# A change to a kernel

A Trainium2 kernel in raw Bass. Each change is traced through the code before it is run; then its result is given, and at the end why.

## The inputs

From the reference program:

~~~python
kernel_name = 'mk_adj_preln_d4_adj_r2_2770e9'
~~~

The reference program's inputs, by name, type and shape:

~~~text
x: float32 [16, 512, 128]
adj: float32 [512, 512]
L0_gnn_alpha_train: float32 [512]
L0_gnn_w: float32 [128, 128]
L0_gnn_d: float32 [128]
L0_gnn_fc_in_w: float32 [128, 128]
L0_gnn_fc_in_b: float32 [128]
L1_gnn_W1: float32 [128, 128]
L1_gnn_b1: float32 [128]
L1_gnn_W2: float32 [128, 128]
L1_gnn_b2: float32 [128]
L2_gnn_W1: float32 [256, 128]
L2_gnn_b1: float32 [256]
L2_gnn_g1: float32 [256]
L2_gnn_be1: float32 [256]
L2_gnn_W2: float32 [128, 256]
L2_gnn_b2: float32 [128]
L2_gnn_g2: float32 [128]
L2_gnn_be2: float32 [128]
L3_gnn_Wg0: float32 [128, 128]
L3_gnn_bg0: float32 [128]
L3_gnn_Wg1: float32 [128, 128]
L3_gnn_bg1: float32 [128]
L3_gnn_Wih: float32 [4, 512, 128]
L3_gnn_Whh: float32 [4, 512, 128]
L3_gnn_bih: float32 [4, 512]
L3_gnn_bhh: float32 [4, 512]
~~~

## The kernel

This version passes the check below. Parts that the changes do not touch are left out, as marked.

~~~python
from contextlib import ExitStack, contextmanager
import numpy as np
import concourse.bass as bass
from concourse import mybir
F32 = mybir.dt.float32
U32 = mybir.dt.uint32
ALU = mybir.AluOpType
ACT = mybir.ActivationFunctionType
AX = mybir.AxisListType
ds = bass.ds
P = 128
NB = 16
N = 512
KB = N // P
D = 128
# ... lines 16 to 20 left out
NEWTON = 8
BIG = 1e30
FAR = -10.0
TOL = 8.0 * 2.0 ** -24
# ... lines 25 to 52 stand in the diff
    return (0, 2, 3) if k == 0 else (0, 2, 1, 3)
def gates_upto(k):
    return 0 if k == 0 else 4 * k - 1
def gates_before(p):
    return sum(NB // nbt // 2 * gates_upto(q) for q, nbt, _ in LSTM_PLAN if q < p)
def parts_before(p):
    return sum(NB // nbt // 2 * 4 * (q - 1) for q, nbt, _ in LSTM_PLAN if q < p)
# ... lines 60 to 68 left out
def _pack(name, n):
    COLS[name] = (sum(c for _, c in COLS.values()), n)
# ... lines 71 to 73 left out
NCOLS = sum(c for _, c in COLS.values())
class Chain:
    def __init__(self, eng, sem):
        self.eng, self.sem, self.n = eng, sem, 0
    def go(self, ins):
        ins.then_inc(self.sem, 1)
        self.n += 1
# ... lines 81 to 86 stand in the diff
    def restart(self):
        self.wait()
        self.eng.sem_clear(self.sem)
        self.n = 0
    @contextmanager
    def loop(self, count):
        self.restart()
        with self.eng.Fori(0, count) as i:
            yield i
            self.restart()
def build(nc, t, out):
    with ExitStack() as ctx:
        def sb(name, shape, dt=F32):
            return ctx.enter_context(nc.sbuf_tensor(name, shape, dt))
        def sem(name):
            return ctx.enter_context(nc.semaphore(name))
        X = sb("X", [P, NB, KB, D])
# ... lines 104 to 107 left out
        WK = sb("WK", [P, 2 * KB, N])
        A = WK[:, 0:KB, :]
        below = WK[:, KB:2 * KB, :]
        adjT = sb("adjT", [P, KB, N])
        ahT = sb("ahT", [P, KB, N])
        eye = sb("eye", [P, KB, N + 1])
        LT = sb("LT", [P, KB, N])
        V = sb("V", [P, KB, N])
# ... lines 116 to 118 left out
        ones = sb("ones", [P, P])
# ... lines 120 to 126 left out
        sm = sb("sm", [P, 64, 4])
        stat = sb("stat", [P, 2, NB, 6])
        lnst = sb("lnst", [P, NB * KB, 6])
        lnmv = sb("lnmv", [P, NB * KB, 2])
# ... lines 131 to 143 stand in the diff
        erow = sb("erow", [P, N + 1])
        srow = sb("srow", [P, N + 1])
        rsrow = sb("rsrow", [P, N])
        bn = sb("bn", [P, 16])
        ps = ctx.enter_context(nc.psum_tensor("ps", [P, 8, 512], F32))
        Hf = H[:, :, :, :].rearrange("p b k d -> p (b k d)")
        def big(base, k):
            return base[:, k * KB * N:(k + 1) * KB * N].rearrange("p (k n) -> p k n", k=KB)
        DO, RR, TT, LE = (big(Hf, k) for k in range(4))
# ... lines 153 to 161 stand in the diff
        def lstm_buf(k, n):
            return Hf[:, k * N:(k + n) * N].rearrange("p (s n) -> p s n", s=n)
        gates = [lstm_buf(0, 4), lstm_buf(4, 4)]
        cell, ctanh, hid, ig = (lstm_buf(8 + 2 * k, 2) for k in range(4))
        B0 = A.rearrange("p k (b d) -> p (k b d)", d=D).rearrange("p (b k d) -> p b k d", b=4, k=KB)
# ... lines 167 to 170 left out
        def r_row(k):
            return (urow, qrow)[k // 4][0:1, (k % 4) * D:(k % 4 + 1) * D]
# ... lines 173 to 177 left out
        ident = same[:, 0, :]
        WihT = V[:, :, :]
        WhhT = QT[:, :, :]
        names = ("loaded", "lstm_loaded", "stored", "dchain", "achain", "pchain",
                 "ones_ready",
                 "pre_row", "pre_sqrt_in", "pre_sqrt_out", "pre_diag", "pre_row2",
# ... lines 184 to 193 stand in the diff
                 "wy_ps", "wy_sb", "w_ps", "w_sb", "back_ps", "back_done", "ut_ps", "ut_sb",
                 "agg_ps", "agg_sb", "h1_ps", "h1_sb", "o_ps", "o_sb", "l1_ps", "l1_done",
                 "c_agg_ps", "c_agg_sb", "c_y_ps", "c_y_seen", "bn1_in", "bn1_out",
# ... lines 197 to 202 left out
        S = {n: sem(n) for n in names}
        gate_ps = [sem(f"gate_ps{s}") for s in range(2)]
        gate_sb = [sem(f"gate_sb{s}") for s in range(2)]
        cell_ready = [sem(f"cell_ready{s}") for s in range(2)]
        cell_tanh = [sem(f"cell_tanh{s}") for s in range(2)]
        hid_ready = [sem(f"hid_ready{s}") for s in range(2)]
# ... lines 209 to 225 left out
        LOADS = 12
        block = ctx.enter_context(nc.Block())
        @block.sync
        def _(sp):
            for dst, src in ((A, t["adj"]), (adjT[:], t["adjT"]), (eye[:], t["eye"]), (below, t["below"]),
                             (cols[:], t["cols"]), (wts[:, 0:11, :], t["wts"]), (rows[:], t["rows"]),
                             (same[:], t["same"]), (middle[:], t["middle"])):
                sp.dma_start(dst, src).then_inc(S["loaded"], 16)
            for q in range(3):
                a, b = (0, 6, 11, 16)[q], (0, 6, 11, 16)[q + 1]
                sp.dma_start(X[:, a:b], t["x"][:, a:b]).then_inc(S["loaded"], 16)
# ... lines 237 to 239 left out
            for b in range(0, NB, 4):
                sp.wait_ge(S["out_ready"], b + 4)
                sp.dma_start(out[:, b:b + 4], X[:, b:b + 4]).then_inc(S["stored"], 16)
            sp.wait_ge(S["stored"], 16 * 4)
        @block.tensor
        def _(pe):
            mm = nc.tensor.matmul
            def turn(dst, src):
                return nc.tensor.transpose(dst, src, ident)
            pe.wait_ge(S["loaded"], 16 * LOADS)
# ... lines 250 to 253 left out
            for k in range(2):
                pe.wait_ge(S["pre_diag"], k + 1)
                mm(ps[:, 1 + k, :], ones[:], (qrow, urow)[k][:], start=True, stop=True).then_inc(S["pre_row2"], 1)
            pe.wait_ge(S["pre_diag"], 3)
            mm(ps[:, 3, :], ones[:], qrow[:], start=True, stop=True).then_inc(S["pre_row2"], 1)
            pe.wait_ge(S["m2_in"], 1)
            mm(ps[:, 4, 0:D], W["wT"], urow[:, 0:D], start=True, stop=True).then_inc(S["m2_ps"], 1)
# ... lines 261 to 294 left out
            def euler_tile(t):
# ... lines 296 to 301 left out
                if k is None:
                    pe.wait_ge(S["x0_ready"], 4 * g + j + 1)
                    for nb in range(KB):
                        m = turn(ps[:, bank, nb * P:(nb + 1) * P], B0[:, j, nb, :])
# ... lines 306 to 308 left out
                if k < EULER:
                    for mb in range(KB):
                        mm(ps[:, bank, :], LT[:, mb, j * P:(j + 1) * P], state(k + 1)[:, :, mb, :],
                           start=(mb == 0), stop=False, skip_group_check=True)
                if k == 0:
                    mm(ps[:, bank, :], ident, w_of[EULER % 2][:, j, :].unsqueeze(1).broadcast_to([P, 4, D]),
                       start=False, stop=False, skip_group_check=True)
                for q in range(4):
                    m = mm(ps[:, bank, q * D:(q + 1) * D], x0T[:, q, j * P:(j + 1) * P],
# ... lines 318 to 379 stand in the diff
                    mm(ps[:, c, :], ones[:], DG_[:, c, :], start=True, stop=True).then_inc(S["row_ready"], 1)
                if lv == 0:
                    for u in range(EULER):
# ... lines 383 to 430 left out
            for q in reversed(range(KB)):
# ... lines 432 to 442 left out
                mm(ps[:, 5, :], MM[:, 3, c], urow[:], start=True, stop=True).then_inc(S["w_ps"], 1)
# ... lines 444 to 543 left out
            for p, nbt, nw in LSTM_PLAN:
                turns = NB // nbt // 2
                M = nbt * nw
# ... lines 547 to 549 left out
                for i in range(turns):
                    for k in range(p):
                        n = i * p + (base + k)
                        done = i * gates_upto(p) + (gates_before(p) + gates_upto(k))
                        for s in range(2):
                            if done > 0:
                                pe.wait_ge(gate_sb[s], done)
# ... lines 557 to 567 left out
            with pe.Fori(0, NB // 2) as i:
                for s in range(2):
                    pe.wait_ge(S["st4"], 2 * i + s + 1)
                    for nb in range(KB):
                        m = turn(ps[:, 4 * s, nb * P:(nb + 1) * P], HS[:, s, nb * P:(nb + 1) * P])
# ... lines 573 to 575 left out
        def _(pool):
            def stage(staged, used):
                with pool.Fori(0, NB // 2) as i:
                    for s in range(2):
                        nc.gpsimd.tensor_copy(HS[:, s, :].rearrange("p (k d) -> p k d", k=KB),
                                              H[:, ds(i * 2 + s, 1), :, :].rearrange("p o k d -> p (o k) d"))\
                            .then_inc(staged, 1)
                    pool.wait_ge(used, i * 2 + 2)
# ... lines 584 to 601 stand in the diff
                for nb in range(KB):
                    pool.wait_ge(S["eu_sb"], (g + 1) * TILES - KB + nb + 1)
                    xb = X[:, 4 * g:4 * g + 4, nb, :]
                    g_.tensor_tensor(xb, xb, B1[:, :, nb, :], ALU.add).then_inc(S["x_added"], 1)
# ... lines 606 to 620 left out
        def _(act):
            fn = nc.scalar.activation
            def ln_root(k):
                act.wait_ge(S["ln_in"], 2 * k + 1)
                fn(lnc[:, 1, :], lnc[:, 0, :], ACT.Sqrt).then_inc(S["ln_root"], 1)
            def ln(k):
                ln_root(k)
                act.wait_ge(S["ln_in"], 2 * k + 2)
                for b in range(NB):
                    for nb in range(KB):
                        c = b * KB + nb
                        m = fn(H[:, b, nb, :], X[:, b, nb, :], ACT.Relu, bias=lnc[:, 3, c:c + 1],
                               scale=lnc[:, 2, c:c + 1])
                    m.then_inc(S["ln_out"], 1)
            act.wait_ge(S["loaded"], 16 * LOADS)
            fn(al[:], wcol["alpha"], ACT.Sigmoid).then_inc(S["alpha_sig"], 1)
            act.wait_ge(S["pre_sqrt_in"], 1)
            fn(sm[:, 2:4, :], sm[:, 0:2, :], ACT.Sqrt).then_inc(S["pre_sqrt_out"], 1)
            ln_root(0)
            def table_fill():
# ... lines 641 to 643 left out
                fn(ST[:, 0, D:D + 1], wcol["fcb"], ACT.Copy).then_inc(S["table_sb"], 1)
# ... lines 645 to 650 left out
            def table_out():
# ... lines 652 to 654 left out
                fn(qrow[0:1, :], ps[0:1, 7, :], ACT.Copy).then_inc(S["table_sb"], 1)
            def w_evict(u):
                act.wait_ge(S["w_tile_ps"], u + 1)
                fn(w_of[u % 2], ps[:, 4 + u % 2, :].rearrange("p (k d) -> p k d", k=KB), ACT.Copy).then_inc(S["w_tile_sb"], 1)
            def euler_input(g):
                if g == 0:
                    act.wait_ge(S["ln_in"], 2)
                for q in range(4):
                    for nb in range(KB):
                        c = (4 * g + q) * KB + nb
                        m = fn(B0[:, q, nb, :], X[:, 4 * g + q, nb, :], ACT.Relu, bias=lnc[:, 3, c:c + 1],
                               scale=lnc[:, 2, c:c + 1])
                    m.then_inc(S["x0_ready"], 1)
            def euler_evict(t):
# ... lines 669 to 672 left out
                if k is None:
                    fn(x0T[:, j, :], ps[:, 4 + t % 4, :], ACT.Copy).then_inc(S["eu_sb"], 1)
                    return
                if k == EULER and j == 0 and g > 0:
# ... lines 677 to 707 stand in the diff
                for i in range(NEWTON):
                    act.wait_ge(S["disc_ready"], lv * (NEWTON + 1) + i + 1)
                    fn(small("root"), small("disc"), ACT.Sqrt).then_inc(S["sqrt_ready"], 1)
# ... lines 711 to 724 left out
                fn(small("root"), small("disc"), ACT.Sqrt).then_inc(S["sqrt_ready"], 1)
                act.wait_ge(S["vt_ps"], lv + 1)
                fn(TT[:, :, 0:w], ps[:, 0:4, 0:w], ACT.Copy).then_inc(S["vt_sb"], 1)
# ... lines 728 to 736 left out
            fn(U[:, :, :], ps[:, 0:4, :], ACT.Copy).then_inc(S["z_ready"], 1)
            act.wait_ge(S["x_added"], 4 * KB)
            with act.Fori(0, LOCAL) as l:
                act.wait_ge(S["y_ps"], l + 1)
                fn(XT_[:, 0:2, :], ps[:, 5:7, :], ACT.Copy).then_inc(S["y_sb"], 1)
            for n in range(KB):
                act.wait_ge(S["vtr_ps"], n + 1)
                fn(VTs, ps[:, 7, :], ACT.Copy).then_inc(S["vtr_sb"], 1)
                act.wait_ge(S["wy_ps"], n + 1)
                fn(urow[:], ps[:, 4, :], ACT.Copy).then_inc(S["wy_sb"], 1)
                act.wait_ge(S["w_ps"], n + 1)
                fn(qrow[:], ps[:, 5, :], ACT.Copy).then_inc(S["w_sb"], 1)
            act.wait_ge(S["ut_ps"], 1)
            fn(UT[:, :, :], ps[:, 0:4, :], ACT.Copy).then_inc(S["ut_sb"], 1)
            ln(1)
            with act.Fori(0, NB // 2) as i:
                for s in range(2):
                    act.wait_ge(S["agg_ps"], i * 2 + s + 1)
                    fn(AG[:, s, :], ps[:, 4 * s, :], ACT.Copy).then_inc(S["agg_sb"], 1)
                for s in range(2):
                    act.wait_ge(S["h1_ps"], i * 2 + s + 1)
                    fn(HR[:, s, :], ps[:, 4 * s + 1, :], ACT.Relu, bias=wcol["b1"]).then_inc(S["h1_sb"], 1)
# ... lines 759 to 765 left out
            fn(bn[:, 4:6], bn[:, 2:4], ACT.Sqrt).then_inc(S["bn1_root"], 1)
            act.wait_ge(S["bn1_in"], 2)
            with act.Fori(0, NB // 2) as i:
                for s in range(2):
                    act.wait_ge(S["d_y_ps"], i * 2 + s + 1)
                    for h in range(2):
                        fn(RL[:, 2 * s + h, :], ps[:, 4 * s + h, :], ACT.Relu, bias=bn[:, 8 + h:9 + h],
                           scale=bn[:, 6 + h:7 + h]).then_inc(S["d_r_sb"], 1)
            act.wait_ge(S["bn2_in"], 1)
            fn(bn[:, 2:3], bn[:, 1:2], ACT.Sqrt).then_inc(S["bn2_root"], 1)
            act.wait_ge(S["bn2_in"], 2)
            with act.Fori(0, NB // 2) as i:
                for s in range(2):
                    fn(RL[:, s, :], H[:, ds(i * 2 + s, 1), :, :].rearrange("p o k d -> p (o k d)"), ACT.Identity,
                       bias=bn[:, 5:6], scale=bn[:, 4:5]).then_inc(S["e_sb"], 1)
                act.wait_ge(S["e_ps"], i * 2 + 2)
            ln(3)
            with act.Fori(0, NB // 2) as i:
                for s in range(2):
                    act.wait_ge(S["g_agg_ps"], i * 2 + s + 1)
                    fn(RL[:, s, :], ps[:, 4 * s, :], ACT.Copy).then_inc(S["g_agg_sb"], 1)
# ... lines 787 to 789 left out
                for s in range(2):
                    act.wait_ge(S["g_agg2_ps"], i * 2 + s + 1)
                    fn(RL[:, 2 + s, :], ps[:, 4 * s + 2, :], ACT.Copy).then_inc(S["g_agg2_sb"], 1)
# ... lines 793 to 798 left out
            for p, nbt, nw in LSTM_PLAN:
                turns, M = NB // nbt // 2, nbt * nw
                for i in range(turns):
                    for k in range(p):
                        n = i * p + (base + k)
                        done = i * gates_upto(p) + (gates_before(p) + gates_upto(k))
                        for s in range(2):
                            for j, q in enumerate(gate_order(k)):
                                act.wait_ge(gate_ps[s], done + (j + 1))
                                if k == 0 and q == 3:
                                    act.wait_ge(hid_ready[s], n)
                                fn(gates[s][:, q, 0:M], ps[:, 4 * s + q, 0:M], ACT.Tanh if q == 2 else ACT.Sigmoid,
                                   bias=lbias[:, 4 * (p - 1) + q:4 * (p - 1) + q + 1]).then_inc(gate_sb[s], 1)
# ... lines 812 to 815 left out
        def _(dve):
            v = nc.vector
            ch = Chain(dve, S["dchain"])
            go, step = ch.go, ch.step
            tt, ts_, stt = v.tensor_tensor, v.tensor_scalar, v.scalar_tensor_tensor
            def ttr(out, a, b, acc, scale=1.0, init=0.0):
                return v.tensor_tensor_reduce(out=out, in0=a, in1=b, scale=scale, scalar=init, op0=ALU.mult,
                                              op1=ALU.add, accum_out=acc)
            def ln(k):
                for c in range(NB * KB):
                    go(v.bn_stats(lnst[:, c, :], X[:, c // KB, c % KB, :]))
                ch.wait()
                for c in range(NB * KB):
                    go(v.bn_aggr(lnmv[:, c, :], lnst[:, c, :]))
                ch.wait()
# ... lines 831 to 833 left out
                stt(lnc[:, 3, :], lnmv[:, :, 0], -1.0, lnc[:, 2, :], ALU.mult, ALU.mult).then_inc(S["ln_in"], 1)
# ... lines 835 to 840 left out
            v.memset(ones[:], 1.0).then_inc(S["ones_ready"], 1)
            dve.wait_ge(S["loaded"], 16 * LOADS)
# ... lines 843 to 846 left out
            ch.wait()
# ... lines 848 to 863 left out
            diagonal(qrow, dinv).then_inc(S["pre_diag"], 1)
            diagonal(urow, dinv2).then_inc(S["pre_diag"], 1)
# ... lines 866 to 869 left out
            ch.wait()
# ... lines 871 to 882 left out
            diagonal(qrow, al[:]).then_inc(S["pre_diag"], 1)
# ... lines 884 to 887 left out
            step(ts_(xcol[:, 0:1], wcol["d"], 0.0, 1.0, ALU.max, ALU.min))
            ts_(urow[:, 0:D], W["wT"], xcol[:, 0:1], None, ALU.mult).then_inc(S["m2_in"], 1)
            dve.wait_ge(S["m2_ps"], 1)
            step(ts_(W["M2"], ident, 1.0 - DT, None, ALU.mult))
            step(stt(W["M2"], ps[:, 4, 0:D], DT, W["M2"], ALU.mult, ALU.add))
            dve.wait_ge(S["pre_row"], 1)
            v.tensor_copy(rsrow[:], ps[:, 0, :]).then_inc(S["lt_ready"], 1)
            tt(lbias[:], wcol["bih"], wcol["bhh"], ALU.add).then_inc(S["lstm_bias"], 1)
            ln(0)
# ... lines 897 to 984 stand in the diff
            for b in range(KB):
                go(v.tensor_copy(QT[:, b, b * P:(b + 1) * P], ident))
            ch.wait()
            go(ts_(srow[:, 1:N], erow_s[:, 0:N - 1], 0.0, 2.0, ALU.is_le, ALU.mult))
            go(stt(erow[:, 0:N], erow_s, -1.0, erow_s, ALU.mult, ALU.max))
            step(v.tensor_copy(qrow[:], drow))
            step(ts_(srow[:, 1:N], srow[:, 1:N], -1.0, None, ALU.add))
            step(tt(qrow[:], qrow[:], erow[:, 0:N], ALU.subtract))
            step(tt(qrow[:, 1:N], qrow[:, 1:N], erow[:, 0:N - 1], ALU.subtract))
            for b in range(KB):
                go(ttr(TT[:, b, 0:P], qrow[:, b * P:(b + 1) * P], ident, small("D")[:, b:b + 1]))
            ch.wait()
            v.tensor_copy(tsc[:, 14:15], ones[:, 0:1]).then_inc(S["tri_done"], 1)
            def merge(lv, w, l):
# ... lines 999 to 1001 left out
                def each(f):
                    for jb in range(KB):
                        go(f(jb))
                    ch.wait()
# ... lines 1006 to 1020 left out
                def together(*ops):
                    for f in ops:
                        go(f())
                    ch.wait()
# ... lines 1025 to 1028 left out
                if w == P:
# ... lines 1030 to 1039 left out
                    ch.wait()
                else:
# ... lines 1042 to 1048 left out
                    ch.wait()
# ... lines 1050 to 1216 left out
            with ch.loop(LOCAL) as l:
# ... lines 1218 to 1220 left out
                mb = m.unsqueeze(1).broadcast_to([P, KB, P])
                tt(blk(MM[:, 0, :]), blk(upper), mb, ALU.mult).then_inc(S["gram_sb"], 1)
                tt(blk(MM[:, 1, :]), blk(lower), mb, ALU.mult).then_inc(S["gram_sb"], 1)
# ... lines 1224 to 1226 left out
                v.tensor_copy(tsc[:, 0:1], tsc[:, 1:2]).then_inc(S["x_upd"], 1)
# ... lines 1228 to 1235 left out
            with dve.Fori(0, NB // 2) as i:
# ... lines 1237 to 1240 left out
                for s in range(2):
                    dve.wait_ge(S["l1_ps"], i * 2 + s + 1)
                    xb = X[:, ds(i * 2 + s, 1), :, :].rearrange("p o k d -> p (o k d)")
                    tt(xb, xb, ps[:, 4 * s + 3, :], ALU.add).then_inc(S["l1_done"], 1)
# ... lines 1245 to 1283 left out
            with dve.Fori(0, NB // 2) as i:
                for s in range(2):
                    dve.wait_ge(S["e_ps"], i * 2 + s + 1)
                    xb = X[:, ds(i * 2 + s, 1), :, :].rearrange("p o k d -> p (o k d)")
# ... lines 1288 to 1292 left out
            for p, nbt, nw in LSTM_PLAN:
                turns, M = NB // nbt // 2, nbt * nw
                for i in range(turns):
                    for k in range(p):
                        n = i * p + (base + k)
                        done = i * gates_upto(p) + (gates_before(p) + gates_upto(k))
# ... lines 1299 to 1320 left out
            with dve.Fori(0, NB // 2) as i:
                for s in range(2):
                    dve.wait_ge(S["out_ps"], i * 2 + s + 1)
                    xb = X[:, ds(i * 2 + s, 1), :, :].rearrange("p o k d -> p (o k d)")
                    tt(xb, xb, ps[:, 4 * s, :], ALU.add).then_inc(S["out_ready"], 1)
def kernel(**inputs):
# ... lines 1327 to 1331 left out
    def blocks(m):
# ... lines 1333 to 1366 left out
~~~

## The check

Each version is built for the chip and then run in the instruction-level simulator with its race detector on. The run must end, and the outputs must be finite and agree with the reference within bounds. A version can fail by a data race, a semaphore race, a deadlock, NaN or inf, wrong values, a read of memory that it has not written, or a refusal by the build. The simulator fills memory that was never written with NaN and refuses most reads of bytes that still belong to an earlier tile.

## Change 1, to the kernel above

~~~diff
--- before.py
+++ after.py
@@ -25,28 +25,11 @@
 TIE = 2.0 ** -24
 EPS = 1e-5
 SKIPS = 4
-REFLECTIONS = N - 2
-PANEL = P // 2
+PANEL = 16
 PANELS = N // PANEL
-def turns_of(p):
-    k, turns = p * PANEL // P, min(PANEL, REFLECTIONS - p * PANEL) // 2
-    if p % 2 == 0 or p == PANELS - 1:
-        return [(0, turns, k)]
-    return [(0, turns - 1, k), (turns - 1, 1, k + 1)]
-def xcol_base(k, b):
-    return KB + sum(P * (KB - q) for q in range(k)) - k * P * (KB - k) - (KB - 1 - b)
-def reflections(eng, ch, step):
-    def panel(p):
-        k = p * PANEL // P
-        for first, count, kb in turns_of(p):
-            if count == 1:
-                for s in range(2):
-                    step(p, p * PANEL + 2 * first + s, 2 * first + s, s, k, kb)
-                continue
-            with (ch.loop(count) if ch else eng.Fori(0, count)) as t:
-                for s in range(2):
-                    step(p, t * 2 + (p * PANEL + s), t * 2 + s, s, k, kb)
-    return panel
+NS = 2 * PANEL
+def panel_rows(p):
+    return range(max(1, p * PANEL), min((p + 1) * PANEL, N - 1))
 LSTM_PLAN = [(p, {1: 1, 2: 2, 3: 2, 4: 4}[p], N // p) for p in range(1, SKIPS + 1)]
 UNITS = sum(NB // nbt // 2 * p for p, nbt, _ in LSTM_PLAN)
 def gate_order(k):
@@ -81,6 +64,11 @@
     def step(self, ins):
         self.go(ins)
         self.wait()
+    def mark(self, ins):
+        self.go(ins)
+        return self.n
+    def need(self, n):
+        self.eng.wait_ge(self.sem, n)
     def wait(self):
         if self.n:
             self.eng.wait_ge(self.sem, self.n)
@@ -131,13 +119,18 @@
         lnc = sb("lnc", [P, 4, NB * KB])
         xcol = sb("xcol", [P, 4])
         tsc = sb("tsc", [P, 16])
-        mark = sb("mark", [P, 1])
-        ecol = sb("ecol", [P, 4])
-        zeros = sb("zeros", [P, 4])
-        selc = sb("selc", [P, 2])
-        craw = sb("craw", [P, 1])
-        cy = sb("cy", [P, 1])
-        cg = sb("cg", [P, 1])
+        SI = sb("SI", [P, KB, NS + 1])
+        SO = sb("SO", [P, KB, NS])
+        E = sb("E", [P, KB, 2])
+        TMP = sb("TMP", [P, 2 * KB * NS])
+        WG = sb("WG", [P, 2 * KB])
+        yv = sb("yv", [P, KB])
+        gv = sb("gv", [P, KB])
+        xm = sb("xm", [P, KB])
+        ymn = sb("ymn", [P, KB])
+        sz = sb("sz", [P, KB])
+        jk = sb("jk", [P, 3, KB])
+        dots = sb("dots", [P, 3])
         srow_u = sb("srow_u", [P, N])
         urow = sb("urow", [P, N])
         qrow = sb("qrow", [P, N])
@@ -153,9 +146,7 @@
         VV, DG_, MM, XT_ = (big(C[:, :], k) for k in range(4))
         zrow, z2row = DG_[:, 3, :], DG_[:, 0, :]
         VTs = XT_[:, 2, :]
-        stack, MN, ms, junk = VV[:, 0, :], VV[:, 1, 0:P], DO[:, 0, :], DO[:, 1, :]
-        xr = VV[:, 2:4, :]
-        grow, marked = TT[:, 0, :], TT[:, 1, :]
+        SIT, SOT = VV[0:NS, 0, :], VV[0:NS, 1, :]
         drow, erow_s = DO[:, 2, :], DO[:, 3, :]
         HS, HS2, AG, HR, OO = (WK[:, 2 * k:2 * k + 2, :] for k in (0, 3, 1, 2, 3))
         RL = WK[:, 2:6, :]
@@ -184,10 +175,8 @@
                  "ln_in", "ln_out",
                  "m2_in", "m2_ps", "lt_ready", "tri_done", "table_in", "table_ps", "table_sb", "w_tile_ps", "w_tile_sb",
                  "x0_ready", "eu_ps", "eu_sb", "x_added",
-                 "zeroed_all", "row0_ps", "x_ready", "xcol_ps", "xcol_ready", "craw_ready", "cy_ps", "cy_ready",
-                 "norm_ready", "root_ready", "s_ready", "ay_ps", "zeroed", "q_ready", "k_ready", "stack_ready",
-                 "cg_ps", "cg_ready", "g_ps", "g_ready", "u_marked", "q_marked",
-                 "ms_ps", "ms_ready", "panel_ps", "panel_added",
+                 "tri_zeroed", "d0_ps", "x_ready", "e_ready", "coef_ps", "root_ready", "ay_ps", "dots_in", "dots_ps",
+                 "uz_in", "uz_ps", "saved", "so_ready", "sit_ps", "sot_ps", "sit_sb", "sot_sb", "panel_ps",
                  "diag_ready", "row_ready", "disc_ready", "sqrt_ready", "v_ready", "vt_ps", "vt_sb",
                  "qn_ps", "qn_sb",
                  "zt_ps", "z_ready", "gram_ps", "gram_sb", "y_ps", "y_sb", "z2_ps", "x_upd", "vtr_ps", "vtr_sb",
@@ -318,62 +307,67 @@
                            W["fcT"] if k == EULER else G[:, k, :], start=(k == EULER and q == 0), stop=(q == 3), skip_group_check=True)
                 m.then_inc(S["eu_ps"], 1)
             pe.wait_ge(S["lt_ready"], 1)
-            def row_select(s, k, kb):
-                mm(ps[:, 3 - s, k * P:N], selc[:, 1 - s:2 - s].broadcast_to([P, P]), A[:, kb, k * P:N],
-                   start=True, stop=False, skip_group_check=True)
-            def keep_clock(k, n):
-                for _ in range(n if k < KB - 1 else 0):
-                    mm(ps[:, 7, k * P:N], ident, eye[:, 0, k * P:N], start=True, stop=True)
-            def row_weights(p, i):
-                pe.wait_ge(S["stack_ready"], i + (p + 1))
-                mm(ps[:, 5, 0:1], MN, stack[:, ds(i + 1, 1)], start=True, stop=True).then_inc(S["cg_ps"], 1)
-            def add_row(i, s, k):
-                pe.wait_ge(S["cg_ready"], i + 1)
-                mm(ps[:, 2 + s, k * P:N], cg[:, 0:1].broadcast_to([P, P]), stack[:, k * P:N],
-                   start=False, stop=True, skip_group_check=True).then_inc(S["g_ps"], 1)
-            def reflect(p, i, j, s, k, kb):
+            def spread(tile, b, c):
+                return tile[:, b, c:c + 1].broadcast_to([P, P])
+            def keep_clock(n):
+                mm(ps[:, 7, 0:n], ident, eye[:, 0, 0:n], start=True, stop=True)
+            def coefficients(r, j, k):
                 for b in range(k, KB):
-                    if b == KB - 1 and k < KB - 1:
-                        row_weights(p, i)
-                        pe.wait_ge(S["craw_ready"], i + 1)
-                        mm(ps[:, 4, 0:1], MN, craw[:], start=True, stop=True).then_inc(S["cy_ps"], 1)
-                    pe.wait_ge(S["xcol_ready"], i * (KB - k) + xcol_base(k, b))
-                    mm(ps[:, 1, k * P:N], xcol[:, b:b + 1].broadcast_to([P, P]), A[:, b, k * P:N],
-                       start=(b == k), stop=False, skip_group_check=True)
-                if k == KB - 1:
-                    row_weights(p, i)
-                    pe.wait_ge(S["craw_ready"], i + 1)
-                    mm(ps[:, 4, 0:1], MN, craw[:], start=True, stop=True).then_inc(S["cy_ps"], 1)
-                add_row(i, s, k)
-                pe.wait_ge(S["cy_ready"], i + 1)
-                mm(ps[:, 1, k * P:N], cy[:, 0:1].broadcast_to([P, P]), stack[:, k * P:N],
-                   start=False, stop=True, skip_group_check=True).then_inc(S["ay_ps"], 1)
-                keep_clock(k, 1)
-                pe.wait_ge(S["zeroed"], i + 1)
-                row_select(s, k, kb)
-                keep_clock(k, 3)
-            pe.wait_ge(S["zeroed_all"], 1)
-            mm(ps[:, 1, :], ident[:, 0:1].broadcast_to([P, P]), A[:, 0, :], start=True, stop=True)\
-                .then_inc(S["row0_ps"], 1)
-            pe.wait_ge(S["x_ready"], 1)
-            mm(ps[:, 2, :], ident[:, 1:2].broadcast_to([P, P]), A[:, 0, :],
-               start=True, stop=False, skip_group_check=True)
-            panel = reflections(pe, None, reflect)
+                    mm(ps[:, 0, 0:2 * j + 1], spread(SI, b, 2 * j), SI[:, b, 0:2 * j + 1],
+                       start=(b == k), stop=(b == KB - 1), skip_group_check=True)
+                pe.wait_ge(S["e_ready"], r)
+                mm(ps[:, 0, P:P + 2 * j + 1], spread(E, k, j % 2), SI[:, k, 0:2 * j + 1],
+                   start=False, stop=True, skip_group_check=True).then_inc(S["coef_ps"], 1)
+            def matvec(j, k, blocks):
+                for nb in blocks:
+                    for mb in range(k, KB):
+                        m = mm(ps[:, 2, nb:nb + 1], A[:, mb, nb * P:(nb + 1) * P], SI[:, mb, 2 * j:2 * j + 1],
+                               start=(mb == k), stop=(mb == KB - 1), skip_group_check=True)
+                return m
+            def reflect(r, j, k):
+                pe.wait_ge(S["x_ready"], r)
+                half = (k + KB) // 2
+                if k < 2:
+                    matvec(j, k, range(k, half))
+                    coefficients(r, j, k)
+                    matvec(j, k, range(half, KB)).then_inc(S["ay_ps"], 1)
+                else:
+                    coefficients(r, j, k)
+                    matvec(j, k, range(k, KB)).then_inc(S["ay_ps"], 1)
+                keep_clock(128)
+                pe.wait_ge(S["dots_in"], r)
+                mm(ps[:, 3, 0:2], ones[:], dots[:, 0:2], start=True, stop=True).then_inc(S["dots_ps"], 1)
+                pe.wait_ge(S["uz_in"], r)
+                mm(ps[:, 4, 0:1], ones[:], dots[:, 2:3], start=True, stop=True).then_inc(S["uz_ps"], 1)
+                keep_clock(128)
+            def panel_update(p):
+                k = (p + 1) * PANEL // P
+                for b in range(k, KB):
+                    m = turn(ps[0:NS, 5, b * P:(b + 1) * P], SI[:, b, 0:NS])
+                m.then_inc(S["sit_ps"], 1)
+                pe.wait_ge(S["so_ready"], p + 1)
+                for b in range(k, KB):
+                    m = turn(ps[0:NS, 6, b * P:(b + 1) * P], SO[:, b, 0:NS])
+                m.then_inc(S["sot_ps"], 1)
+                pe.wait_ge(S["sit_sb"], p + 1)
+                pe.wait_ge(S["sot_sb"], p + 1)
+                for b in range(k, KB):
+                    mm(ps[:, b, k * P:N], SOT[:, b * P:(b + 1) * P], SIT[:, k * P:N], start=True, stop=True)\
+                        .then_inc(S["panel_ps"], 1)
+            pe.wait_ge(S["tri_zeroed"], 1)
+            mm(ps[:, 1, 0:1], ident[:, 0:1].broadcast_to([P, P]), A[:, 0, 0:1], start=True, stop=True)\
+                .then_inc(S["d0_ps"], 1)
             for p in range(PANELS):
-                panel(p)
-                if p == PANELS - 1:
-                    row_weights(p, REFLECTIONS)
-                    add_row(REFLECTIONS, 0, KB - 1)
-                    break
-                k = (p + 1) * PANEL // P
-                pe.wait_ge(S["stack_ready"], (p + 1) * PANEL + p + 1)
-                mm(ps[:, 6, k * P:N], MN, stack[:, k * P:N], start=True, stop=True).then_inc(S["ms_ps"], 1)
-                pe.wait_ge(S["ms_ready"], p + 1)
-                for b in range(k, KB):
-                    m = mm(ps[:, 4 + b, k * P:N], stack[:, b * P:(b + 1) * P], ms[:, k * P:N], start=True, stop=True)
-                m.then_inc(S["panel_ps"], 1)
-                pe.wait_ge(S["panel_added"], p + 1)
-                row_select(1, k, turns_of(p)[-1][2])
+                for r in panel_rows(p):
+                    reflect(r, r % PANEL, r // P)
+                if p < PANELS - 1:
+                    panel_update(p)
+            pe.wait_ge(S["x_ready"], N - 1)
+            pe.wait_ge(S["e_ready"], N - 1)
+            mm(ps[:, 0, P:P + NS - 1], spread(E, KB - 1, 1), SI[:, KB - 1, 0:NS - 1],
+               start=True, stop=True).then_inc(S["coef_ps"], 1)
+            pe.wait_ge(S["dots_in"], N - 1)
+            mm(ps[:, 3, 0:1], ones[:], dots[:, 0:1], start=True, stop=True).then_inc(S["dots_ps"], 1)
             def merge(lv, w):
                 for c in range(3):
                     pe.wait_ge(S["diag_ready"], lv * 3 + c + 1)
@@ -584,18 +578,12 @@
             ch = Chain(pool, S["pchain"])
             go, step = ch.go, ch.step
             g_ = nc.gpsimd
-            def reflect(p, i, j, s, k, kb):
-                pool.wait_ge(S["s_ready"], i + 1)
-                go(g_.tensor_tensor(mark[:], ident[:, ds(j, 1)], ident[:, ds(j + PANEL, 1)], ALU.add))
-                go(g_.tensor_copy(selc[:, 1 - s:2 - s], ident[:, ds(i + (2 - kb * P), 1)]))
-                step(g_.tensor_copy(ecol[:, k:KB].unsqueeze(2), eye[:, k:KB, ds(i + 1, 1)]))
-                step(g_.tensor_scalar(ecol[:, k:KB], ecol[:, k:KB], tsc[:, 7:8], None, ALU.mult))
-                step(g_.tensor_tensor(V[:, k:KB, ds(i, 1)], ecol[:, k:KB].unsqueeze(2), xcol[:, k:KB].unsqueeze(2), ALU.add))
-                pool.wait_ge(S["ay_ps"], i + 1)
-                g_.tensor_copy(A[:, k:KB, ds(i + 1, 1)], zeros[:, k:KB].unsqueeze(2)).then_inc(S["zeroed"], 1)
-            panel = reflections(pool, ch, reflect)
-            for p in range(PANELS):
-                panel(p)
+            pool.wait_ge(S["loaded"], 16 * LOADS)
+            for r in range(1, N):
+                k, c = (r - 1) // P, r % 2
+                if r > 1:
+                    pool.wait_ge(S["x_ready"], r - 1)
+                g_.tensor_copy(E[:, k:KB, c:c + 1], eye[:, k:KB, r:r + 1]).then_inc(S["e_ready"], 1)
             pool.wait_ge(S["tri_done"], 1)
             g_.memset(x0T[:, :, :], 0.0).then_inc(S["table_in"], 1)
             for g in range(4):
@@ -677,31 +665,21 @@
                     act.wait_ge(S["x_added"], KB * g)
                 fn(state(k)[:, :, j, :], ps[:, 4 + t % 4, :].rearrange("p (b d) -> p b d", b=4), ACT.Copy)\
                     .then_inc(S["eu_sb"], 1)
-            def row_weights(i):
-                act.wait_ge(S["cg_ps"], i + 1)
-                fn(cg[:], ps[:, 5, 0:1], ACT.Copy).then_inc(S["cg_ready"], 1)
-            def reflect(p, i, j, s, k, kb):
-                w = slice(k * P, N)
-                act.wait_ge(S["norm_ready"], i + 1)
-                fn(tsc[:, 1:2], tsc[:, 0:1], ACT.Sqrt).then_inc(S["root_ready"], 1)
-                row_weights(i)
-                act.wait_ge(S["cy_ps"], i + 1)
-                fn(cy[:], ps[:, 4, 0:1], ACT.Copy).then_inc(S["cy_ready"], 1)
-                act.wait_ge(S["g_ps"], i + 1)
-                fn(grow[:, w], ps[:, 2 + s, w], ACT.Copy).then_inc(S["g_ready"], 1)
-                act.wait_ge(S["s_ready"], i + 1)
-                fn(marked[0:PANEL, w], xr[0:PANEL, s, w], ACT.Copy).then_inc(S["u_marked"], 1)
-                act.wait_ge(S["q_ready"], i + 1)
-                fn(marked[PANEL:P, w], qrow[PANEL:P, w], ACT.Identity, scale=tsc[PANEL:P, 8:9]).then_inc(S["q_marked"], 1)
-            panel = reflections(act, None, reflect)
+            def reflect(r, j, k):
+                act.wait_ge(S["coef_ps"], r)
+                fn(tsc[:, 1:2], ps[:, 0, 2 * j:2 * j + 1], ACT.Sqrt, bias=tsc[:, 2:3]).then_inc(S["root_ready"], 1)
+                act.wait_ge(S["uz_in"], r)
+                fn(erow_s[:, r - 1:r], tsc[:, 5:6], ACT.Copy)
+                fn(srow_u[:, r - 1:r], tsc[:, 8:9], ACT.Copy)
+                fn(V[:, k:KB, r - 1:r], SI[:, k:KB, 2 * j:2 * j + 1], ACT.Copy).then_inc(S["saved"], 1)
+            act.wait_ge(S["tri_zeroed"], 1)
             for p in range(PANELS):
-                panel(p)
-                if p == PANELS - 1:
-                    row_weights(REFLECTIONS)
-                    break
-                k = (p + 1) * PANEL // P
-                act.wait_ge(S["ms_ps"], p + 1)
-                fn(ms[:, k * P:N], ps[:, 6, k * P:N], ACT.Copy).then_inc(S["ms_ready"], 1)
+                for r in panel_rows(p):
+                    reflect(r, r % PANEL, r // P)
+                if p < PANELS - 1:
+                    k = (p + 1) * PANEL // P
+                    act.wait_ge(S["sit_ps"], p + 1)
+                    fn(SIT[:, k * P:N], ps[0:NS, 5, k * P:N], ACT.Copy).then_inc(S["sit_sb"], 1)
             def merge(lv, w):
                 if lv == 0:
                     table_fill()
@@ -897,88 +875,133 @@
             go(v.memset(V[:], 0.0))
             go(v.memset(srow_u[:], 1.0))
             go(v.memset(erow_s, 0.0))
-            go(v.memset(zeros[:], 0.0))
+            go(v.memset(SI[:], 0.0))
+            go(v.memset(SO[:], 0.0))
+            go(v.memset(tsc[:, 2:3], 1e-33))
             ch.wait()
-            v.tensor_copy(tsc[:, 0:1], ones[:, 0:1]).then_inc(S["zeroed_all"], 1)
-            def clear_stack():
-                go(v.memset(stack, 0.0))
-                go(ts_(MN[:, 0:PANEL], ident[:, PANEL:P], -1.0, None, ALU.mult))
-                go(ts_(MN[:, PANEL:P], ident[:, 0:PANEL], -1.0, None, ALU.mult))
-                ch.wait()
-                v.tensor_copy(tsc[:, 13:14], ones[:, 0:1]).then_inc(S["stack_ready"], 1)
-            def column_and_norm(s, k):
+            step(tt(SI[:, :, 2:3], A[:, :, 0:1], below[:, :, 0:1], ALU.mult))
+            v.tensor_copy(tsc[:, 0:1], ones[:, 0:1]).then_inc(S["tri_zeroed"], 1)
+            v.tensor_copy(tsc[:, 3:4], ones[:, 0:1]).then_inc(S["x_ready"], 1)
+            dve.wait_ge(S["d0_ps"], 1)
+            go(v.tensor_copy(drow[:, 0:1], ps[:, 1, 0:1]))
+            def column(tile, k, c):
+                return tile[:, k:KB, c:c + 1].rearrange("p b o -> p (b o)")
+            def corrections(j, vecs, k):
+                nv, nb, n = len(vecs), KB - k, 2 * j
+                out = TMP[:, 0:nv * nb * n].rearrange("p (v b c) -> p v b c", v=nv, b=nb)
+                so = SO[:, k:KB, 0:n].unsqueeze(1).broadcast_to([P, nv, nb, n])
+                co = ps[:, 0, :].rearrange("p (v c) -> p v c", c=P)[:, vecs[0]:vecs[-1] + 1, 0:n]                    .unsqueeze(2).broadcast_to([P, nv, nb, n])
+                return out, tt(out, so, co, ALU.mult)
+            def reduced(out, vecs, k):
+                nv, nb = len(vecs), KB - k
+                return v.tensor_reduce(WG[:, 0:nv * nb].rearrange("p (v b) -> p v b", v=nv), out, AX.X, ALU.add)
+            def reflect(p, r, j, k, prev):
+                nb, last = KB - k, j == PANEL - 1 and p < PANELS - 1
+                x, z = column(SI, k, 2 * j), column(SI, k, 2 * j + 1)
+                e, a, mask = column(E, k, r % 2), column(A, k, r), column(below, k, r)
+                y, g, xb, yb, szv = yv[:, k:KB], gv[:, k:KB], xm[:, k:KB], ymn[:, k:KB], sz[:, k:KB]
+                n2, x1 = ps[:, 0, 2 * j:2 * j + 1], ps[:, 0, P + 2 * j:P + 2 * j + 1]
+                ay, xy, y1, uz = ps[:, 2, k:KB], ps[:, 3, 0:1], ps[:, 3, 1:2], ps[:, 4, 0:1]
+                root, sg, rc, c1, un, nbeta, s_, nib, u1, sn, uy, cc, k2, yd = (
+                    tsc[:, n:n + 1] for n in (1, 3, 4, 5, 6, 7, 8, 9, 10, 11, 12, 13, 14, 15))
+                if prev:
+                    ch.need(prev)
+                dve.wait_ge(S["coef_ps"], r)
+                if j > 0:
+                    out, m = corrections(j, (0, 1), k)
+                    m_prod = ch.mark(m)
+                go(ts_(sg, x1, 0.0, -0.5, ALU.is_ge, ALU.add))
+                go(tt(xb, x, mask, ALU.mult))
+                if j > 0:
+                    ch.need(m_prod)
+                    m_red = ch.mark(reduced(out, (0, 1), k))
+                dve.wait_ge(S["root_ready"], r)
+                m_rc = ch.mark(v.reciprocal(rc, root))
+                if j > 0:
+                    ch.need(m_red)
+                    go(tt(g, a, WG[:, nb:2 * nb], ALU.add))
+                else:
+                    go(v.tensor_copy(g, a))
+                ch.need(m_rc)
+                m_c1 = ch.mark(stt(c1, rc, n2, root, ALU.mult, ALU.add))
+                dve.wait_ge(S["ay_ps"], r)
+                if j > 0:
+                    m_y = ch.mark(tt(y, ay, WG[:, 0:nb], ALU.add))
+                else:
+                    m_y = ch.mark(v.tensor_copy(y, ay))
+                if r > 1:
+                    dve.wait_ge(S["saved"], r - 1)
+                ch.need(m_c1)
+                m_nb = ch.mark(tt(nbeta, c1, sg, ALU.mult))
+                ch.need(m_y)
+                go(ttr(jk[:, 0, k:KB], x, y, dots[:, 0:1]))
+                ttr(jk[:, 1, k:KB], e, y, dots[:, 1:2]).then_inc(S["dots_in"], 1)
+                ch.need(m_nb)
+                m_un = ch.mark(stt(un, x1, nbeta, nbeta, ALU.add, ALU.mult))
+                go(tt(u1, x1, nbeta, ALU.add))
+                go(stt(z, g, nbeta, y, ALU.mult, ALU.add))
+                ch.need(m_un)
+                m_s = ch.mark(v.reciprocal(tsc[:, 8:10], tsc[:, 6:8]))
+                m_u = ch.mark(stt(x, e, nbeta, x, ALU.mult, ALU.add))
+                ch.need(m_s)
+                go(stt(yb, y, nib, mask, ALU.mult, ALU.mult))
+                ch.need(m_u)
+                ttr(jk[:, 2, k:KB], x, z, dots[:, 2:3]).then_inc(S["uz_in"], 1)
+                go(tt(sn, s_, nib, ALU.mult))
+                go(ts_(column(SO, k, 2 * j + 1), x, s_, -1.0, ALU.mult, ALU.mult))
+                m_sn = ch.mark(ts_(szv, z, s_, None, ALU.mult))
+                dve.wait_ge(S["dots_ps"], r)
+                m_uy = ch.mark(stt(uy, nbeta, y1, xy, ALU.mult, ALU.add))
+                go(ts_(yd, y1, nib, None, ALU.mult))
+                ch.need(m_uy)
+                m_cc = ch.mark(tt(cc, uy, sn, ALU.mult))
+                ch.need(m_cc)
+                m = stt(column(SI, k, 2 * j + 2), xb, cc, yb, ALU.mult, ALU.subtract)
+                if last:
+                    go(m)
+                else:
+                    m.then_inc(S["x_ready"], 1)
+                go(stt(drow[:, r:r + 1], u1, cc, yd, ALU.mult, ALU.subtract))
+                dve.wait_ge(S["uz_ps"], r)
+                m_k2 = ch.mark(ts_(k2, uz, s_, s_, ALU.mult, ALU.mult))
+                ch.need(m_k2)
+                m = stt(column(SO, k, 2 * j), x, k2, szv, ALU.mult, ALU.subtract)
+                if last:
+                    m.then_inc(S["so_ready"], 1)
+                    return None
+                return ch.mark(m)
+            def panel_update(p):
+                k = (p + 1) * PANEL // P
+                dve.wait_ge(S["sit_ps"], p + 1)
+                dve.wait_ge(S["saved"], (p + 1) * PANEL - 1)
+                go(v.tensor_copy(column(SI, k, 0), column(SI, k, NS)))
+                dve.wait_ge(S["sot_ps"], p + 1)
+                v.tensor_copy(SOT[:, k * P:N], ps[0:NS, 6, k * P:N]).then_inc(S["sot_sb"], 1)
+                done = sum(KB - (q + 1) * PANEL // P for q in range(p))
                 for b in range(k, KB):
-                    ttr(urow[:, b * P:(b + 1) * P], xr[:, s, b * P:(b + 1) * P], ident, xcol[:, b:b + 1])\
-                        .then_inc(S["xcol_ready"], 1)
-                ttr(junk[:, k * P:N], xr[:, s, k * P:N], xr[:, s, k * P:N], tsc[:, 0:1], init=1e-33)\
-                    .then_inc(S["norm_ready"], 1)
-            dve.wait_ge(S["row0_ps"], 1)
-            go(v.tensor_copy(xr[:, 0, :], ps[:, 1, :]))
-            step(v.tensor_copy(A[:, :, 0:1], zeros[:].unsqueeze(2)))
-            step(v.tensor_copy(drow[:, 0:1], xr[:, 0, 0:1]))
-            v.tensor_copy(xr[:, 0, 0:1], zeros[:, 0:1]).then_inc(S["x_ready"], 1)
-            dve.wait_ge(S["x_ready"], 1)
-            column_and_norm(0, 0)
-            clear_stack()
-            def reflect(p, i, j, s, k, kb):
-                w = slice(k * P, N)
-                x, q, g = xr[:, s, w], qrow[:, w], grow[:, w]
-                root, x1, sg, q1, c1, c2, u1, kap, xd = (tsc[:, n:n + 1] for n in (1, 2, 3, 4, 5, 11, 12, 14, 15))
-                nbeta, s_, nib, uq = (tsc[:, n:n + 1] for n in (7, 8, 9, 10))
-                go(v.tensor_copy(x1, xr[:, s, ds(i + 1, 1)]))
-                dve.wait_ge(S["stack_ready"], i + (p + 1))
-                ttr(junk[:, w], stack[:, w], x, craw[:]).then_inc(S["craw_ready"], 1)
-                ch.wait()
-                go(ts_(sg, x1, 0.0, -0.5, ALU.is_ge, ALU.add))
-                dve.wait_ge(S["root_ready"], i + 1)
-                step(v.reciprocal(c1, root))
-                step(stt(c1, c1, tsc[:, 0:1], root, ALU.mult, ALU.add))
-                step(tt(nbeta, c1, sg, ALU.mult))
-                go(tt(xr[:, s, ds(i + 1, 1)], x1, nbeta, ALU.add))
-                go(tt(u1, x1, nbeta, ALU.add))
-                step(stt(tsc[:, 6:7], x1, nbeta, nbeta, ALU.add, ALU.mult))
-                v.reciprocal(tsc[:, 8:10], tsc[:, 6:8]).then_inc(S["s_ready"], 1)
-                go(v.tensor_copy(erow_s[:, ds(i, 1)], nbeta))
-                dve.wait_ge(S["s_ready"], i + 1)
-                go(v.tensor_copy(srow_u[:, ds(i, 1)], s_))
-                dve.wait_ge(S["g_ready"], i + 1)
-                dve.wait_ge(S["ay_ps"], i + 1)
-                stt(q, g, nbeta, ps[:, 1, w], ALU.mult, ALU.add).then_inc(S["q_ready"], 1)
-                dve.wait_ge(S["q_ready"], i + 1)
-                go(v.tensor_copy(q1, qrow[:, ds(i + 1, 1)]))
-                ttr(junk[:, w], x, q, uq).then_inc(S["k_ready"], 1)
-                step(stt(urow[:, w], q, nib, g, ALU.mult, ALU.subtract))
-                dve.wait_ge(S["k_ready"], i + 1)
-                go(ts_(c2, uq, nib, q1, ALU.mult, ALU.subtract))
-                go(ts_(kap, uq, s_, s_, ALU.mult, ALU.mult))
-                step(v.tensor_copy(xd, urow[:, ds(i + 1, 1)]))
-                dve.wait_ge(S["u_marked"], i + 1)
-                go(tt(c2, c2, s_, ALU.mult))
-                go(v.tensor_copy(urow[:, ds(i + 1, 1)], zeros[:, 0:1]))
-                step(v.tensor_copy(xr[:, s, ds(i + 1, 1)], zeros[:, 0:1]))
-                stt(xr[:, 1 - s, w], x, c2, urow[:, w], ALU.mult, ALU.subtract).then_inc(S["x_ready"], 1)
-                go(stt(drow[:, ds(i + 1, 1)], u1, c2, xd, ALU.mult, ALU.subtract))
-                dve.wait_ge(S["zeroed"], i + 1)
-                dve.wait_ge(S["x_ready"], i + 2)
-                column_and_norm(1 - s, k)
-                dve.wait_ge(S["q_marked"], i + 1)
-                go(stt(stack[:, w], marked[:, w], mark[:], stack[:, w], ALU.mult, ALU.add))
-                step(stt(MN[:, ds(j, 1)], ident[:, ds(j, 1)], kap, ident[:, ds(j + PANEL, 1)], ALU.mult, ALU.subtract))
-                v.tensor_copy(stack[:, ds(i + 1, 1)], zeros[:, 0:1]).then_inc(S["stack_ready"], 1)
-            panel = reflections(dve, ch, reflect)
+                    dve.wait_ge(S["panel_ps"], done + b - k + 1)
+                    m = tt(A[:, b, k * P:N], A[:, b, k * P:N], ps[:, b, k * P:N], ALU.add)
+                    if b == KB - 1:
+                        m.then_inc(S["x_ready"], 1)
+                    else:
+                        go(m)
             for p in range(PANELS):
-                panel(p)
+                ch.restart()
+                prev = None
+                for r in panel_rows(p):
+                    prev = reflect(p, r, r % PANEL, r // P, prev)
                 if p < PANELS - 1:
-                    k = (p + 1) * PANEL // P
-                    dve.wait_ge(S["panel_ps"], p + 1)
-                    for b in range(k, KB):
-                        go(tt(A[:, b, k * P:N], A[:, b, k * P:N], ps[:, 4 + b, k * P:N], ALU.add))
-                    ch.wait()
-                    v.tensor_copy(tsc[:, 13:14], ones[:, 0:1]).then_inc(S["panel_added"], 1)
-                    clear_stack()
-            dve.wait_ge(S["g_ps"], REFLECTIONS + 1)
-            go(ts_(erow_s[:, N - 2:N - 1], xr[:, 0, N - 1:N], -1.0, None, ALU.mult))
-            go(v.tensor_copy(drow[:, N - 1:N], ps[:, 2, N - 1:N]))
+                    panel_update(p)
+            dve.wait_ge(S["coef_ps"], N - 1)
+            out, m = corrections(PANEL - 1, (1,), KB - 1)
+            step(m)
+            step(reduced(out, (1,), KB - 1))
+            step(tt(gv[:, KB - 1:KB], A[:, KB - 1, N - 1:N], WG[:, 0:1], ALU.add))
+            tt(dots[:, 0:1], gv[:, KB - 1:KB], E[:, KB - 1, 1:2], ALU.mult).then_inc(S["dots_in"], 1)
+            dve.wait_ge(S["saved"], N - 2)
+            go(ts_(erow_s[:, N - 2:N - 1], ps[:, 0, P + NS - 2:P + NS - 1], -1.0, None, ALU.mult))
+            dve.wait_ge(S["dots_ps"], N - 1)
+            go(v.tensor_copy(drow[:, N - 1:N], ps[:, 3, 0:1]))
             go(v.memset(erow[:], 0.0))
             go(v.memset(srow[:], 1.0))
             step(v.memset(QT[:], 0.0))
~~~

### Trace

1. The diff, hunk by hunk.
   - Constants: `PANEL = 16`, so `PANELS` = 32 and `NS` = 32; `panel_rows(p)` replaces the `reflections` machinery.
   - `Chain` gains `mark` and `need`.
   - Buffers: the old small columns leave; `SI`, `SO`, `E`, `TMP`, `WG`, `yv`, `gv`, `xm`, `ymn`, `sz`, `jk`, `dots` arrive; `SIT`, `SOT` alias `VV[0:NS, 0/1]`.
   - Semaphores: new `tri_zeroed`, `d0_ps`, `e_ready`, `coef_ps`, `dots_in`, `dots_ps`, `uz_in`, `uz_ps`, `saved`, `so_ready`, `sit_*`, `sot_*`.
   - PE: coefficients in bank 0, matvec in bank 2, dots in 3, uz in 4, transposes in 5 and 6, clock filler in 7, panel update in banks k..3.
   - Pool: writes unit columns `E`, parity r % 2.
   - ACT: root, then saves to `erow_s`, `srow_u`, `V`; evicts `SIT`.
   - DVE: reflection, panel update and final entries rewritten.

2. Trips. `panel_rows(0)` is 1..15, middle panels 16 rows, `panel_rows(31)` is 496..510. `x_ready`: 1 from setup, then one per reflection; the last row of a panel (j = 15) gives its increment through the panel update's `b == KB - 1`. After row 15 and update 0 the value is 16, which row 16 needs. At the end it is 511 = N - 1, which PE awaits. `coef_ps` ends at 510 + 1 = 511, `dots_in` at 511, `saved` at 510 = N - 2. Counts agree, and no cycle shows.

3. Does `panel_ps` agree? PE gives KB - k per panel with k = (p + 1) // 8. DVE sums `KB - (q + 1) * PANEL // P` for q < p, then awaits `done + b - k + 1`. For p = 7, done = 28, k = 1, waits 29, 30, 31, matching three increments. Closed.

4. Is `E` reused too early? Pool writes row r after `x_ready >= r - 1`, which follows every use of `E` in row r - 2, the last user of that parity. DVE had waited `coef_ps` there, so the PE read is done. The first DVE read of row r follows `coef_ps >= r`, and PE waited `e_ready >= r`. Closed.

5. Accumulation bits in bank 0. The first group starts at b == k over columns 0:2j+1; the second, at P:P+2j+1, has start=False. The Trainium skill's PSUM page says that a matmul with first_mm clears bits over the whole bank, and a later one without it overwrites where the bit is clear. Columns P onward hold clear bits, so the second group overwrites. Bank 2 groups run one after another, each with its own start, and cleared bits leave finished data alone. Correct.

6. Are bank 0 reads safe against the next row's writes? ACT reads n2 and signals `root_ready`, which DVE awaits; DVE reads of x1 and the coefficients come before `need(m_cc)`, and PE writes only after `x_ready`. ACT and DVE may read bank 0 together after `coef_ps`. The skill's PSUM page counts read against read on silicon; neither read alters bytes, so for the simulator this remains a small doubt.

7. First reads of the new buffers. `SI` and `SO` are memset; column 2 gets `A[:, :, 0:1] * below`; panel 0 begins at j = 1 with zero columns 0 and 1. `tsc[:, 2:3]` holds 1e-33. `TMP`, `WG`, `gv`, `yv` are written before being read, with `need` between, and `dots` with `dots_in` or `uz_in` between. `SIT` and `SOT` are written from k*P on and read from there. `tsc[:, 6:8]` is un and nbeta, both written before the reciprocal. No unwritten read here.

8. Does overwriting x with u disturb a reader? DVE writes `x` after `ay_ps >= r`; PE completes in order, so coefficient and matvec reads are done. ACT copies `SI` into `V` after `uz_in`, issued after `m_u`. The panel's copy into `SI` column 0 waits `sit_ps` and `saved`. Ordered.

9. Algebra of one reflection. nbeta = c1 * (±0.5), c1 = n2/root + root, hence c1 = 2·|x| and nbeta = ±|x|. u = x + nbeta·e, s = 1/un with un = (x1 + nbeta)·nbeta, nib = 1/nbeta, z = y + nbeta·g. The new column below r is xb·cc − nib·y with cc = s·nib·(xy + nbeta·y1), as coded. The diagonal u1·cc − nib·y1 also agrees. `SO` even = k2·u − s·z and odd = −s·u match the rank-two update. Garbage in indices below r is masked by `mask` and by zeros in x. The recurrence is right.

10. What does ACT save? Slots in DVE's tuple: root 1, sg 3, rc 4, c1 5, un 6, nbeta 7, s_ 8, nib 9. ACT writes `fn(srow_u[:, r - 1:r], tsc[:, 8:9], ACT.Copy)`, which is s_, as before. It writes `fn(erow_s[:, r - 1:r], tsc[:, 5:6], ACT.Copy)`. Slot 5 is c1, not nbeta. The removed line was `go(v.tensor_copy(erow_s[:, ds(i, 1)], nbeta))`.

11. Does a later line halve or sign it? The printed consumers are `ts_(srow[:, 1:N], erow_s..., 0.0, 2.0, ALU.is_le, ALU.mult)`, taking the sign, and `stt(erow[:, 0:N], erow_s, -1.0, erow_s, ALU.mult, ALU.max)`, taking the magnitude. No factor 0.5 appears. The last entry, index 510, is −x1 unscaled, consistent with nbeta and not with c1. So entries 0..509 carry twice the off-diagonal magnitude and always a positive sign. For a column with |x| = 0.3, `erow` gets 0.6. `qrow = drow - erow` then uses it as the tridiagonal to be solved, while `V` holds the true reflectors. The eigenpairs belong to another matrix.

12. Could that read be a race first? DVE writes c1 of row r before its `saved` wait, but after `root_ready >= r`. ACT issues that root after the three saves of row r − 1, and the PSUM page calls the ScalarE queue strict FIFO; `saved` itself covers its two unsignalled copies the same way. The overwrite is therefore ordered. All inputs are finite, so no NaN is forced: the merge solver works on a finite symmetric tridiagonal.

13. Operands: `uy` reads y1 as a pointer scalar and xy as its one PSUM tensor; other two-source ops have one PSUM tensor at most. Transposes of `SI[:, b, 0:NS]` give 32 partitions, legal. Pool touches SBUF only.

14. Weighing: step 10 is certain on every schedule and reaches the eigenvectors and the output. The shared bank 0 read is only a possibility. The forecast is a run that ends with finite but wrong outputs, because `erow_s` receives 2·|x|.

Verdict before the run: it gives wrong values (chance of passing: 4 in 100).

### Result

The version failed with a data race.

~~~text
PsumBankConflict: PSUM bank conflict (core 0): Activation READ(ps) and the earlier DVE READ(ps) both use PSUM bank 0, partitions 0-31, and nothing orders them: the earlier instruction is DVE instruction #213 and engine Activation is only synchronized with DVE instructions through #210.
Prior Instruction I-19243 : DVE TensorScalarPtr out=[dt.float32@tsc_set+3:[[16, 128], [1, 1]]] in=[dt.float32@ps_set+130:[[4096, 128], [1, 1]], 0, -0.5] op0=AluOpType.is_ge reverse0=False op1=AluOpType.add reverse1=False apply_transpose=False is_tensor_scalar_addr=False is_scalar_tensor_tensor=False is_tensor_tensor_scan=False negate_second_output=False  update:S[dchain]++1
Current Instruction I-14134 : ACT Activation wait:S[coef_ps]>=1 out=[dt.float32@tsc_set+1:[[16, 128], [1, 1]]] in=[dt.float32@ps_set+2:[[4096, 128], [1, 1]], dt.float32@tsc_set+2:[[16, 128], [1, 1]], 1, 0] func=ActivationFunctionType.Sqrt  update:S[root_ready]++1
~~~

## Trying a fix

The message sets ACT's `Sqrt` read of `ps_set+2` (n2 of row 1) against DVE's `is_ge` read of `ps_set+130` (x1), both in PSUM bank 0. DVE #213 lies beyond #210, the last that ACT is synchronized with. Both engines pass on `coef_ps` >= 1; DVE awaits `root_ready` only after `corrections` and `sg`. Step 6 took this for a small doubt, but read against read also needs order. The new `reflect` sets it off. A repair must put every DVE read of bank 0 after ACT's: the existing `root_ready` wait, moved up, covers them all without a new semaphore. Separately, steps 10 and 11 hold: ACT saves slot 5, `c1`, into `erow_s`, where slot 7, `nbeta`, is needed; that line is mended too.

~~~diff
--- before.py
+++ after.py
@@ -670,5 +670,5 @@
                 fn(tsc[:, 1:2], ps[:, 0, 2 * j:2 * j + 1], ACT.Sqrt, bias=tsc[:, 2:3]).then_inc(S["root_ready"], 1)
                 act.wait_ge(S["uz_in"], r)
-                fn(erow_s[:, r - 1:r], tsc[:, 5:6], ACT.Copy)
+                fn(erow_s[:, r - 1:r], tsc[:, 7:8], ACT.Copy)
                 fn(srow_u[:, r - 1:r], tsc[:, 8:9], ACT.Copy)
                 fn(V[:, k:KB, r - 1:r], SI[:, k:KB, 2 * j:2 * j + 1], ACT.Copy).then_inc(S["saved"], 1)
@@ -908,4 +908,5 @@
                     ch.need(prev)
                 dve.wait_ge(S["coef_ps"], r)
+                dve.wait_ge(S["root_ready"], r)
                 if j > 0:
                     out, m = corrections(j, (0, 1), k)
@@ -916,5 +917,4 @@
                     ch.need(m_prod)
                     m_red = ch.mark(reduced(out, (0, 1), k))
-                dve.wait_ge(S["root_ready"], r)
                 m_rc = ch.mark(v.reciprocal(rc, root))
                 if j > 0:
~~~

ACT's root needs only `coef_ps` and the constant bias, so the earlier wait closes no cycle. The next root follows `x_ready`, which comes after `need(m_cc)` and so after all bank 0 reads of the row. Slot 7 is rewritten only after `saved` >= r - 1, so the save is ordered and carries sign and magnitude. No count changes. The run stopped at row 1, so a hidden fault in panel updates or numerics remains possible, but a pass is more likely. Chance of passing: 77 in 100.

The patched version failed with a data race.

~~~text
RaceCondition: Single-core race (core 0)
READ(SO) without proper synchronization with prior op WRITE(SO) which is DVE instruction #16097, but this READ is only synchronized with DVE instructions through #16096.
Prior Instruction I-43422 : DVE TensorScalarPtr wait:S[dchain]>=372 out=[dt.float32@SO_set+124:[[128, 128], [1, 1]]] in=[dt.float32@SI_set+127:[[132, 128], [1, 1]], dt.float32@tsc_set+14:[[16, 128], [1, 1]], dt.float32@sz_set+3:[[4, 128], [1, 1]]] op0=AluOpType.mult reverse0=False op1=AluOpType.subtract reverse1=False apply_transpose=False is_tensor_scalar_addr=False is_scalar_tensor_tensor=True is_tensor_tensor_scan=False negate_second_output=False  update:S[dchain]++1
[cut]
~~~

### A second try, on top of the first

The bank 0 conflict is gone; a fault that it hid now shows. The message, cut after its first instruction, names DVE #16097 writing `SO_set+124`: with `NS` = 32 that is block 3, column 28, the even column of j = 14. Its inputs `SI_set+127` (3 * 33 + 28) and slot 14, `k2`, agree. Panel 31 ends at row 510, which is j = 14, so this is the last `SO` write and `prev` holds its mark. The tail then waits only `coef_ps` >= N - 1, which came through an `x_ready` issued before that write, and `corrections(PANEL - 1, (1,), KB - 1)` likely makes the named read, of columns 0 to 29, one instruction too early. Inside a panel `ch.need(prev)` covers this; between panels `ch.restart()` does. The tail needs the same: `ch.wait()` before it, covering every chained write.

~~~diff
--- before.py
+++ after.py
@@ -993,4 +993,5 @@
                 if p < PANELS - 1:
                     panel_update(p)
+            ch.wait()
             dve.wait_ge(S["coef_ps"], N - 1)
             out, m = corrections(PANEL - 1, (1,), KB - 1)
~~~

`ch.wait()` awaits the chain count after the `SO` write of row 510, so the product reads finished bytes. All awaited increments are DVE's own and already issued, so no deadlock arises and no count changes. The remaining tail uses `step`, and its other inputs arrive through `coef_ps`, `saved` and `dots_ps`. All reflections have now run without a reported race; what stays open is the accuracy of the outputs and the later phases. Chance of passing: 86 in 100.

The patched version passed the check.

The passing run confirms the last patch as a cure for the tail's `SO` read. `ch.need(prev)` there would wait for the same count, so no overlap is lost. The first patch holds back DVE's `corrections`, `sg` and `xb` until ACT's root. Slot 7 was never tested alone. The unchained `so_ready` write is covered both by `ch.restart()` and by `panel_ps`; no `corrections` reads its column, 30. "A repair must put every DVE read of bank 0 after ACT's" is too strict: the early DVE reads could instead be ordered before ACT's read. The patched version was not run on a chip.

## Why change 1 failed

Two rules decide the case. By the message and the Trainium skill's PSUM page alike, two engines may not use one bank and quadrant at once, reads against reads included. Before the change ACT took its root from `tsc[:, 0:1]` in SBUF, after `norm_ready`, so that pair could not arise.

Second, by the later message, a DVE instruction that reads what DVE wrote needs proper synchronization with that write: a wait or an explicit drain. Earlier `stack` reads waited for `stack_ready`.

A chip would be exposed to the first fault too. The page measured ScalarE-read with VectorE-read raising `PSUM_COLLISION` on 20 of 20 executes, mostly with wrong reader data, and different columns give no protection. Those streams were longer than this single element; this kernel was not run on a chip.

The trace in hindsight. Step 6 reached the right lines and dismissed them: "neither read alters bytes, so for the simulator this remains a small doubt". It assumed, unchecked, that the checker treats reads as harmless, although it had just cited the page's rule. What should have prompted a check is that `root_ready` is awaited after DVE's first reads of the bank, in every row from row 1 on. Step 14 then ranked the pair as "only a possibility", though the missing order is certain on every schedule and is met long before any output is compared.

Step 7 asked for a `need` between write and read, but only of other buffers and not of `SO`. Following `prev` past the last panel would have shown that the tail does not await it before its product reads `SO`.

Steps 10 and 11 name a real further fault by the code, and the patched version has it corrected, `tsc[:, 7:8]`. Its effect on values was not run, because the conflict stopped the failing version first and the first patch already held the correction.

To carry over. When a change lets ScalarE and VectorE start on the same semaphore, list every PSUM bank and quadrant each reads or writes before the next wait between them. A shared one is a conflict even if both only read, and in different columns. Then check the code after the loop: a wait at the head of each iteration does not cover a read in the tail.
